# Edge-feature aggregation in round 0: fp32 one-hot matmuls straight from the loaded edge rows, with the row offsets computed on GpSimd

A Trainium2 kernel in raw Bass, reviewed for correctness before it was run.

## The reference

~~~python
import numpy as np
import jax
import jax.numpy as jnp
def _softmax(x, axis=-1):
    return jax.nn.softmax(x, axis=axis)
def _gelu(x):
    return jax.nn.gelu(x, approximate=True)
def _silu(x):
    return jax.nn.silu(x)
def _sigmoid(x):
    return jax.nn.sigmoid(x)
def _layernorm(x, axis=-1, eps=1e-05):
    m = jnp.mean(x, axis=axis, keepdims=True)
    v = jnp.var(x, axis=axis, keepdims=True)
    return (x - m) / jnp.sqrt(v + eps)
def _scatter_add(tgt, idx, src, axis=0):
    return tgt.at[idx].add(src)
def _segment_sum(src, seg, n):
    return jax.ops.segment_sum(src, seg, n)
kernel_name = 'mk_gnn_resnorm_d2_gnn_r8_7a89f3'
def setup_inputs(seed: int=0):
    np.random.seed(seed)
    _w = jnp.asarray
    def _rec_inputs():
        import jax
        import jax.numpy as jnp
        _gk = jax.random.key(seed)
        x = -0.000202 + 1 * jax.random.normal(jax.random.fold_in(_gk, 1), (12500, 64), jnp.float32)
        src = jax.random.randint(jax.random.fold_in(_gk, 2), (400000,), 0, 12500, jnp.int32)
        dst = jnp.minimum((12500 * jax.random.uniform(jax.random.fold_in(_gk, 3), (400000,)) ** 2.0).astype(jnp.int32), 99999)
        _o = jnp.argsort(dst, stable=True)
        src = src[_o]
        dst = dst[_o]
        edge_attr_64 = -5.16925e-05 + 1.00005 * jax.random.normal(jax.random.fold_in(_gk, 12), (400000, 64), jnp.float32)
        return (x, src, dst, edge_attr_64)
    x, src, dst, edge_attr_64 = _rec_inputs()
    def _L0_gnn_setup():
        import jax, jax.numpy as jnp
        import numpy as np
        N, E, D_IN, D_OUT = (12500, 100000, 64, 64)
        key = jax.random.key(seed)
        k_x, k_s, k_d, k_w1, k_b1, k_w2, k_b2 = jax.random.split(key, 7)
        x = jax.random.normal(k_x, (N, D_IN), dtype=jnp.float32)
        src = jax.random.randint(k_s, (E,), 0, N, dtype=jnp.int32)
        dst = jax.random.randint(k_d, (E,), 0, N, dtype=jnp.int32)
        s1 = 1.0 / np.sqrt(2 * D_IN)
        W_fc = jax.random.uniform(k_w1, (2 * D_IN, D_OUT), minval=-s1, maxval=s1, dtype=jnp.float32)
        b_fc = jax.random.uniform(k_b1, (D_OUT,), minval=-s1, maxval=s1, dtype=jnp.float32)
        s2 = 1.0 / np.sqrt(D_IN)
        W_res = jax.random.uniform(k_w2, (D_IN, D_OUT), minval=-s2, maxval=s2, dtype=jnp.float32)
        b_res = jax.random.uniform(k_b2, (D_OUT,), minval=-s2, maxval=s2, dtype=jnp.float32)
        return {'x': x, 'src': src, 'dst': dst, 'W_fc': W_fc, 'b_fc': b_fc, 'W_res': W_res, 'b_res': b_res}
    _L0_gnn_all = _L0_gnn_setup()
    _L0_gnn_in = {k: v for k, v in _L0_gnn_all.items() if k in ('W_fc', 'b_fc', 'W_res', 'b_res')}
    del _L0_gnn_all
    def _L1_gnn_setup():
        import jax, jax.numpy as jnp
        import numpy as np
        N_NODES = 12500
        N_EDGES = 200000
        D = 64
        def _general_conv(x, edge_attr, src, dst, Wm, bm, We, be, Ws, bs):
            msg = x[src] @ Wm + bm + edge_attr @ We + be
            agg = jax.ops.segment_sum(msg, dst, num_segments=x.shape[0])
            return agg + x @ Ws + bs
        key = jax.random.key(seed)
        ks = jax.random.split(key, 16)
        s = 1.0 / np.sqrt(D)
        x = jax.random.normal(ks[0], (N_NODES, D), dtype=jnp.float32)
        edge_index = jax.random.randint(ks[1], (2, N_EDGES), 0, N_NODES, dtype=jnp.int64)
        edge_attr = jax.random.normal(ks[2], (N_EDGES, D), dtype=jnp.float32)
        p = {}
        names = ['Wm1', 'We1', 'Ws1', 'Wm2', 'We2', 'Ws2']
        for i, n in enumerate(names):
            p[n] = jax.random.normal(ks[3 + i], (D, D), dtype=jnp.float32) * s
        for n in ['bm1', 'be1', 'bs1', 'bm2', 'be2', 'bs2']:
            p[n] = jnp.zeros((D,), dtype=jnp.float32)
        return {'x': x, 'edge_index': edge_index, 'edge_attr': edge_attr, **p}
    _L1_gnn_all = _L1_gnn_setup()
    _L1_gnn_in = {k: v for k, v in _L1_gnn_all.items() if k in ('Wm1', 'bm1', 'We1', 'be1', 'Ws1', 'bs1', 'Wm2', 'bm2', 'We2', 'be2', 'Ws2', 'bs2')}
    del _L1_gnn_all
    return {'x': x, 'src': src, 'dst': dst, 'edge_attr_64': edge_attr_64, 'L0_gnn_W_fc': _L0_gnn_in['W_fc'], 'L0_gnn_b_fc': _L0_gnn_in['b_fc'], 'L0_gnn_W_res': _L0_gnn_in['W_res'], 'L0_gnn_b_res': _L0_gnn_in['b_res'], 'L1_gnn_Wm1': _L1_gnn_in['Wm1'], 'L1_gnn_bm1': _L1_gnn_in['bm1'], 'L1_gnn_We1': _L1_gnn_in['We1'], 'L1_gnn_be1': _L1_gnn_in['be1'], 'L1_gnn_Ws1': _L1_gnn_in['Ws1'], 'L1_gnn_bs1': _L1_gnn_in['bs1'], 'L1_gnn_Wm2': _L1_gnn_in['Wm2'], 'L1_gnn_bm2': _L1_gnn_in['bm2'], 'L1_gnn_We2': _L1_gnn_in['We2'], 'L1_gnn_be2': _L1_gnn_in['be2'], 'L1_gnn_Ws2': _L1_gnn_in['Ws2'], 'L1_gnn_bs2': _L1_gnn_in['bs2']}
def reference(x, src, dst, edge_attr_64, L0_gnn_W_fc, L0_gnn_b_fc, L0_gnn_W_res, L0_gnn_b_res, L1_gnn_Wm1, L1_gnn_bm1, L1_gnn_We1, L1_gnn_be1, L1_gnn_Ws1, L1_gnn_bs1, L1_gnn_Wm2, L1_gnn_bm2, L1_gnn_We2, L1_gnn_be2, L1_gnn_Ws2, L1_gnn_bs2):
    import jax
    import jax.numpy as jnp
    def _L0_gnn_ref(x, src, dst, W_fc, b_fc, W_res, b_res):
        import jax, jax.numpy as jnp
        import numpy as np
        N, E, D_IN, D_OUT = (12500, 100000, 64, 64)
        n = x.shape[0]
        agg = jax.ops.segment_sum(x[src], dst, num_segments=n)
        deg = jax.ops.segment_sum(jnp.ones_like(dst, dtype=x.dtype), dst, num_segments=n)
        mean = agg / jnp.maximum(deg, 1.0)[:, None]
        h = jnp.concatenate([x, mean], axis=-1) @ W_fc + b_fc
        h = jax.nn.relu(h)
        h = h + x @ W_res + b_res
        return h
    def _L1_gnn_ref(x, edge_index, edge_attr, Wm1, bm1, We1, be1, Ws1, bs1, Wm2, bm2, We2, be2, Ws2, bs2):
        import jax, jax.numpy as jnp
        import numpy as np
        N_NODES = 12500
        N_EDGES = 200000
        D = 64
        def _general_conv(x, edge_attr, src, dst, Wm, bm, We, be, Ws, bs):
            msg = x[src] @ Wm + bm + edge_attr @ We + be
            agg = jax.ops.segment_sum(msg, dst, num_segments=x.shape[0])
            return agg + x @ Ws + bs
        src, dst = (edge_index[0], edge_index[1])
        h = _general_conv(x, edge_attr, src, dst, Wm1, bm1, We1, be1, Ws1, bs1)
        h = jax.nn.relu(h)
        out = _general_conv(h, edge_attr, src, dst, Wm2, bm2, We2, be2, Ws2, bs2)
        return out
    edge_index = jnp.stack([src, dst])
    x = _layernorm(x + _L0_gnn_ref(x, src, dst, L0_gnn_W_fc, L0_gnn_b_fc, L0_gnn_W_res, L0_gnn_b_res), axis=-1)
    x = _layernorm(x + _L1_gnn_ref(x, edge_index, edge_attr_64, L1_gnn_Wm1, L1_gnn_bm1, L1_gnn_We1, L1_gnn_be1, L1_gnn_Ws1, L1_gnn_bs1, L1_gnn_Wm2, L1_gnn_bm2, L1_gnn_We2, L1_gnn_be2, L1_gnn_Ws2, L1_gnn_bs2), axis=-1)
    return x
_drawn_inputs = setup_inputs
def setup_inputs(seed=0):
    import zlib
    import numpy as np
    out = dict(_drawn_inputs(seed))
    spreads = {'L1_gnn_bm1': (0.0, 0.1),
     'L1_gnn_be1': (0.0, 0.1),
     'L1_gnn_bs1': (0.0, 0.62),
     'L1_gnn_bm2': (0.0, 0.363),
     'L1_gnn_be2': (0.0, 0.325),
     'L1_gnn_bs2': (0.0, 0.8)}
    factors = {}
    for name, (base, spread) in spreads.items():
        noise = np.random.default_rng([zlib.crc32(name.encode()), seed]).standard_normal(out[name].shape)
        drawn = base * np.exp(spread * noise) if base else spread * noise
        out[name] = jnp.asarray(drawn.astype(out[name].dtype))
    for name, factor in factors.items():
        out[name] = (out[name] * factor).astype(out[name].dtype)
    return out
~~~

## The kernel before

This version passed the check below.

Parts that the change does not touch are left out, as marked.

~~~python
from contextlib import ExitStack
import concourse.bass as bass
from concourse import mybir
F32 = mybir.dt.float32
F16 = mybir.dt.float16
BF16 = mybir.dt.bfloat16
I32 = mybir.dt.int32
I16 = mybir.dt.int16
ALU = mybir.AluOpType
ACT = mybir.ActivationFunctionType
ENG = mybir.EngineType
AX = mybir.AxisListType
P = 128
EPS = 1e-5
WD = 4
N_NODES, N_EDGES = 12500, 400000
BLOCKS = -(-N_NODES // P)
REGIONS = ((4, 3), (6, 2), (28, 1))
WPB = P // WD
def regions():
    found, step = [], 0
    for n, (b, k) in enumerate(REGIONS):
# ... lines 23 to 37 left out
def gnn_program(nc, step_c, x, src, dst, edge_attr, W_fc, b_fc, W_res, b_res,
                Wm1, bm1, We1, be1, Ws1, bs1, Wm2, bm2, We2, be2, Ws2, bs2, out):
    N, D = x.shape
    E = src.shape[0]
    assert (N, E) == (N_NODES, N_EDGES)
    T = E // P
    FULL, REST = N // P, N % P
    NPAD = BLOCKS * P
    B0 = REGIONS[0][0]
    DB = BLOCKS - B0
    ITERS = DB // 2
    D0 = B0 * P
    REG, CSTEPS = regions()
    CG = -(-CSTEPS // P)
    HIS = BLOCKS
    WIN = HIS * WD
    HALF = HIS // 2
    G = 8
    SG = -(-(T + BLOCKS - 1) // P)
    SPAD = SG * P
    BESIDE = DB * G
    TP, TC = 125, T // 125
    EG = 5
    GROUPS = T // EG
    EB = 8
    LAG = 3
    ESTEPS = -(-(GROUPS + BLOCKS - 1) // EB) * EB
    ES = -(-(ESTEPS + 1) // P)
    NB = 7
    NITER = BLOCKS // NB
    F1 = D + 1
    FAR = 1.0e6
    NEVER = 1 << 14
    CW = CG * P
    PIECES = 8
    HB, RING = 4, 8
    YW = BLOCKS * 3 * D // 2
    UNION = 2 * CW + RING * (P + WIN) // 2
    PATH = SPAD + 2 * ES * P + P
    MORE = (SPAD - BESIDE) // (2 * G)
    BG, BC = -(-SG // 4), -(-CG // 4)
    BE = -(-TC // 4)
# ... lines 80 to 84 left out
    with ctx:
        def sb(name, shape, dt=F32):
            return ctx.enter_context(nc.sbuf_tensor(name, shape, dt))
        def sem(name):
            return ctx.enter_context(nc.semaphore(name))
        def sems(name, n):
            return [sem(f"{name}{i}") for i in range(n)]
        x_pad = nc.dram_tensor("x_pad", [NPAD, D], F32).ap()
        x1_tab = nc.dram_tensor("x1_tab", [NPAD, D], F32).ap()
        y_tab = nc.dram_tensor("y_tab", [NPAD, 3 * D], BF16).ap()
        a_dram = [nc.dram_tensor(f"a_dram{j}", [ITERS, 2, P, HALF * P], F16).ap() for j in range(2)]
        left_dram = nc.dram_tensor("left_dram", [T, P], F32).ap()
        last_dram = nc.dram_tensor("last_dram", [T], I32).ap()
        need_dram = nc.dram_tensor("need_dram", [T], F32).ap()
        path_dram = nc.dram_tensor("path_dram", [PATH], I16).ap()
        base_dram = nc.dram_tensor("base_dram", [ES * P], F32).ap()
        acc = sb("acc", [P, BLOCKS, D])
        early = sb("early", [P, YW])
        msg = sb("msg", [P, 2 * G, 3 * D], BF16)
        abuf = sb("abuf", [P, 2, HIS * P], F16)
        union = sb("union", [P, UNION])
        code_g = sb("code_g", [P, SPAD], F16)
        src_g = sb("src_g", [P, SPAD], I16)
        path = sb("path", [1, G + PATH], I16)
        base_e = sb("base_e", [P, ES * P])
        ident = sb("ident", [P, P])
        lane16 = sb("lane16", [P, WIN], F16)
        lanef = sb("lanef", [P, P])
        epst = sb("epst", [P, 1])
        zpad = sb("zpad", [P - REST, D])
        idx = sb("idx", [P, 2 * G], I32)
        hot_g = sb("hot_g", [P, 2 * G, P], F16)
        part_d = sb("part_d", [P, 2, D])
        step_no = sb("step_no", [P, SG])
        sc = sb("sc", [P, 2, CG])
        small = sb("small", [P, 19, CG])
        gidx = sb("gidx", [P, 3, CG], I32)
        rdeg = sb("rdeg", [P, BLOCKS])
        w_in = sb("w_in", [F1, 2, D])
        w_ys = sb("w_ys", [F1, 3, 2, D])
        w_e = sb("w_e", [D, 2, D])
        bme = sb("bme", [P, 2, 2, D])
        mean = sb("mean", [P, NB])
        sdev = sb("sdev", [P, NB])
        ps = ctx.enter_context(nc.psum_tensor("ps", [P, 8, 512], F32))
# ... lines 130 to 139 left out
        TW = TC * P
# ... lines 141 to 149 left out
        leave16, taken16 = (af[:, 0:T].bitcast(I16)[:, k * T:(k + 1) * T] for k in range(2))
        hits = easf[:, 0:T].bitcast(F16)[:, 0:T]
        ones_g, leave_e = easf[:, T:T + GROUPS], easf[:, 2 * T:2 * T + GROUPS].bitcast(I16)[:, 0:GROUPS]
        rows_gd, rows_gs = af[:, 0:SPAD], af[:, SPAD:2 * SPAD].bitcast(I32)
        rows_ct = af[:, 2 * SPAD:2 * SPAD + CW].bitcast(I32)
        before_ct = af[:, 2 * SPAD:2 * SPAD + CW]
        rows_cd, rows_cs = code_h.bitcast(I32), code_l.bitcast(I32)
        at = [0]
        def carve(n):
            at[0] += n
            assert at[0] <= HIS * P
            return af[:, at[0] - n:at[0]]
        dst_e = carve(EG * GROUPS).rearrange("p (g j) -> p g j", j=EG)
        dst_rows = carve(TW)[0:TP, :]
        feats = union[:, 0:EB * EG * D].rearrange("p (s j d) -> p s j d", s=EB, d=D)
        rests = union[:, EB * EG * D:2 * EB * EG * D].rearrange("p (s j d) -> p s j d", s=EB, d=D)
        EPW = -(-EG * 3 * F1 // 2)
        parts = [union[:, 2 * EB * EG * D + h * EPW:2 * EB * EG * D + (h + 1) * EPW].bitcast(BF16)[:, 0:EG * 3 * F1]
                 for h in range(EB)]
        assert 2 * EB * EG * D + EB * EPW <= UNION
        parts4 = [v.rearrange("p (j c d) -> p j c d", c=3, d=F1) for v in parts]
        hot_e = carve(EB * EG * P // 2).bitcast(F16).rearrange("p (s j c) -> p s j c", s=EB, c=P)
        NEXT = 4 * NB * D + 2 * NB * P
        nrows = [af[:, c:c + NB * D].rearrange("p (b d) -> p b d", d=D) for c in (0, NEXT)]
        feat = af[:, NB * D:2 * NB * D].rearrange("p (b d) -> p b d", d=D)
        t2 = af[:, 2 * NB * D:3 * NB * D].rearrange("p (b d) -> p b d", d=D)
        xT = af[0:F1, 3 * NB * D:3 * NB * D + NB * P]
        eT = af[0:D, 3 * NB * D + NB * P:3 * NB * D + 2 * NB * P]
        ecopy = af[:, 3 * NB * D + 2 * NB * P:4 * NB * D + 2 * NB * P].rearrange("p (b d) -> p b d", d=D)
        regs = smallf[:, 11 * CG:11 * CG + 64]
        trT = sb("trT", [64, P], I16)[:, :]
        trF = sb("trF", [64, P])[:, :]
        mu, root = smallf[:, 0:BLOCKS], smallf[:, 4 * CG:4 * CG + BLOCKS]
        s_const = sem("s_const")
        s_v = sem("s_v")
        s_zero = sem("s_zero")
        s_w = sem("s_w")
        s_ld = sems("s_ld", 4)
        s_st = sems("s_st", 3)
        s_bc = sems("s_bc", 2)
        s_lde = sem("s_lde")
        s_xpad = sem("s_xpad")
        s_g = sems("s_g", 5)
        s_pt = sem("s_pt")
        s_pc = sem("s_pc")
        s_path = sem("s_path")
        s_path_in = sem("s_path_in")
        e_in = sems("e_in", EB)
        e_one = sems("e_one", EB)
        e_rem = sems("e_rem", EB)
        e_two = sems("e_two", EB)
        e_three = sems("e_three", EB)
        e_hot = sems("e_hot", EB)
        e_mm = sems("e_mm", EB)
        e_add = sem("e_add")
        made = sem("made")
        stepped = sem("stepped")
        evacd = sem("evacd")
        b_used = sems("b_used", 2)
        b_red = sems("b_red", 2)
        stored = sems("stored", 2)
        a_in = [sems(f"a_in{j}_", 2) for j in range(2)]
        a_used = [sems(f"a_used{j}_", 2) for j in range(2)]
        d_red = sems("d_red", 2)
        staged = [sems(f"staged{r}_", 2) for r in range(3)]
        claimed = sem("claimed")
        gathered = [sems(f"gathered{r}_", 2) for r in range(3)]
        marked = [sems(f"marked{r}_", 2) for r in range(3)]
        gsum = [sems(f"gsum{r}_", 2) for r in range(3)]
        gred = [sems(f"gred{r}_", 2) for r in range(3)]
        s_add = sems("s_add", 3)
        round_done = sem("round_done")
        n_in = sem("n_in")
# ... lines 223 to 237 left out
        START = 20
        NV, FEAT, NT, NC = (5, 18, 9), (0, 11, 1), (2, 5, 3), (1, 4, 2)
        vb = [START + NITER * sum(NV[:r]) for r in range(4)]
        tb = [NITER * sum(NT[:r]) for r in range(4)]
        cb = [NITER * sum(NC[:r]) for r in range(4)]
        def load(engine, frm, n, top, skip=G):
            _, v = nc.values_load_multi_w_load_instructions(
                path[0:1, bass.ds(frm + skip, n)], engines=(engine,), min_val=0, max_val=top,
                skip_runtime_bounds_check_because="clamped to this range when the path was made")
            return v
        def flat(v):
            return v.rearrange("p b d -> p (b d)")
        @block.vector
        def _(dve):
            V = nc.vector
            count = [0]
            def step(ins, name=None):
                count[0] += 1
                ins.then_inc(s_v, 1)
                dve.wait_ge(s_v, count[0])
                if name:
                    mark[name] = count[0]
            V.memset(path[0:1, 0:G], 0).then_inc(s_zero, 1)
            V.memset(w_ys[D:F1, :, :, :], 0.0).then_inc(s_zero, 1)
            dve.sem_inc(e_add, EB)
            for free in [*d_red, *b_red, *(y for z in gred for y in z), *s_add]:
# ... lines 264 to 377 left out
            for r in range(3):
                V.memset(xT[D:F1, :], 1.0).then_inc(s_ones, 1)
                with dve.Fori(0, NITER // 2) as pair:
                    for half in range(2):
# ... lines 382 to 432 left out
                def g_add(it, j, before):
                    bs = load(ENG.DVE, (it * 2 + j) * G, G, BLOCKS - 1)
                    dve.wait_ge(gsum[r][j], it + 2)
                    for k in range(G):
                        to = flat(acc[:, bass.ds(bs[k], 1), :])
                        V.tensor_tensor(to, to, ps[:, 6 + j, k * D:(k + 1) * D], ALU.add).then_inc(s_add[r], 1)
                        dve.wait_ge(s_add[r], before + (k + 1))
                    dve.sem_inc(gred[r][j], 1)
                if r == 0:
                    step(V.memset(ps[:, 4, :], 0.0))
                    step(V.memset(ps[:, 7, :], 0.0), "zeros")
                    for b0, blocks, K, s0 in REG:
                        with dve.Fori(0, blocks // 2) as i:
                            for j in range(2):
                                it = i + b0 // 2
                                g_mark(it, j)
                                for q in range(WPB * K):
# ... lines 450 to 456 left out
                                    if q % HB == HB - 1:
                                        last.then_inc(made, 1)
                                    part, odd = divmod(q - 8 * K, 2 * K)
                                    if part < 0 or odd or part > G + 2:
# ... lines 461 to 494 left out
                if r:
                    with dve.Fori(0, ITERS) as i:
                        for j in range(2):
# ... lines 498 to 502 left out
                            before = i * (2 * (G + 1)) + (1 + j * (G + 1))
                            to = flat(acc[:, bass.ds(i * 2 + (B0 + j), 1), :])
                            V.tensor_tensor(to, to, part_d[:, j, :], ALU.add).then_inc(s_add[r], 1)
                            dve.wait_ge(s_add[r], before + 1)
                            g_add(i, j, before + 1)
                more = load(ENG.DVE, PATH - P, 1, MORE)[0]
                with dve.If(more > 0):
                    with dve.Fori(0, more) as i:
                        for j in range(2):
                            g_mark(i + ITERS, j)
                            g_add(i + ITERS, j, i * (2 * G) + (1 + DB * (G + 1) + (0 if r else G + 2) + j * G))
                dve.sem_inc(round_done, 1)
                if r:
                    continue
                dve.wait_ge(s_lde, 16)
                step(V.tensor_copy(dst_rows, dst_rows.bitcast(I32)), "dst_e")
                dve.wait_ge(s_pc, 1 + 2 * BG + 2 * BC + BE)
                step(V.memset(eas[:, :, :], 0.0))
                for v in parts4:
                    step(V.memset(v[:, :, :, D:F1], 0.0))
                    step(V.memset(v[:, :, 0, D:F1], 1.0), "ones_e")
                step(V.memset(ps[:, EB - LAG:EB, 0:F1], 0.0), "zeros_e")
                with dve.Fori(0, ESTEPS // EB) as i:
                    grp = load(ENG.DVE, i * EB + (SPAD + ES * P), EB, GROUPS - 1)
                    bs = load(ENG.DVE, i * EB + SPAD, EB, BLOCKS - 1, skip=G - LAG)
                    for h in range(EB):
                        dve.wait_ge(e_mm[h], i + 1)
                        V.scalar_tensor_tensor(hot_e[:, h, :, :],
                                               flat(dst_e[:, bass.ds(grp[h], 1), :]).unsqueeze(2).to_broadcast([P, EG, P]),
                                               base_e[:, bass.ds(i * EB + h, 1)],
                                               lane16[:, 0:P].unsqueeze(1).to_broadcast([P, EG, P]),
                                               ALU.subtract, ALU.is_equal).then_inc(e_hot[h], 1)
                        if h % 2:
                            dve.wait_ge(e_two[h], i + 1)
                            V.tensor_tensor(parts4[h][:, :, 2, 0:D], rests[:, h, :, :], parts4[h][:, :, 1, 0:D],
                                            ALU.subtract).then_inc(e_three[h], 1)
                        b = (h - LAG) % EB
                        dve.wait_ge(e_mm[b], i + (2 if h >= LAG else 1))
                        dve.wait_ge(e_add, i * EB + (h + EB))
                        to = flat(eas[:, bass.ds(bs[h], 1), :])
                        V.tensor_tensor(to, to, ps[:, b, 0:F1], ALU.add).then_inc(e_add, 1)
                last = load(ENG.DVE, SPAD + ESTEPS - LAG, LAG, BLOCKS - 1)
                for k in range(LAG):
                    dve.wait_ge(e_mm[EB - LAG + k], ESTEPS // EB + 1)
                    dve.wait_ge(e_add, ESTEPS + k + EB)
                    to = flat(eas[:, bass.ds(last[k], 1), :])
                    V.tensor_tensor(to, to, ps[:, EB - LAG + k, 0:F1], ALU.add).then_inc(e_add, 1)
                dve.wait_ge(e_add, ESTEPS + LAG + EB)
                step(V.tensor_scalar(rdeg[:, :], eas[:, :, D], 1.0, None, ALU.max))
                step(V.reciprocal(rdeg[:, :], rdeg[:, :]))
                dve.sem_inc(round_done, 1)
            fin = [0]
            def last_step(ins):
# ... lines 556 to 581 left out
        def _(pe):
# ... lines 583 to 586 left out
            def prepare(first, end):
                for n in range(first, end):
                    ready, items = jobs[n]
                    pe.wait_ge(s_v, ready)
                    if n >= 4:
                        pe.wait_ge(s_pc, n - 3)
                    for c, (frm, m, k, _) in enumerate(items):
                        last = pe.transpose(ps[0:m, n % 4, c * P:c * P + k], frm, ident[0:k, 0:k])
                    last.then_inc(s_pt, 1)
            prepare(0, len(jobs) - BE)
            for r in range(3):
# ... lines 598 to 603 left out
                with pe.Fori(0, NITER // 2) as pair:
                    for half in range(2):
# ... lines 606 to 625 left out
                        if r == 1:
                            for b in range(NB):
                                last = nc.tensor.matmul(both(b), xT[:, b * P:(b + 1) * P],
                                                        w_in[:, :, :].rearrange("f c d -> f (c d)"), start=True, stop=True)
                            last.then_inc(n_t, 1)
                        if r:
                            pe.wait_ge(n_v, i * NV[r] + (FEAT[r] + vb[r]))
# ... lines 633 to 640 left out
                        else:
                            for b in range(NB):
                                last = nc.tensor.matmul(both(b)[:, 0:D], xT[0:D, b * P:(b + 1) * P],
                                                        w_ys[0:D, 0, 0, :], start=True, stop=True)
                        last.then_inc(n_t, 1)
                pe.wait_ge(n_v, vb[r + 1])
                def g_multiply(it, j):
# ... lines 648 to 650 left out
                    for k in range(G):
                        s = j * G + k
                        for c in range(3):
                            last = nc.tensor.matmul(ps[:, 6 + j, k * D:(k + 1) * D], hot_g[:, s, :],
                                                    msg[:, s, c * D:(c + 1) * D], start=c == 0, stop=c == 2)
                    last.then_inc(gsum[r][j], 1)
                def dense(buffer, bank, h0, h1):
                    for hi in range(h0, h1):
# ... lines 659 to 661 left out
                if r == 0:
                    pe.wait_ge(s_v, mark["zeros"])
                    for b0, blocks, K, s0 in REG:
                        with pe.Fori(0, blocks // 2) as i:
                            for j in range(2):
                                it = i + b0 // 2
                                for q in range(WPB * K):
# ... lines 669 to 683 left out
                                    last = dense(1 - j, 5 - j, HIS * (piece - 1) // PIECES, HIS * piece // PIECES)
                                last.then_inc(b_used[1 - j], 1)
                                g_multiply(it, j)
                    pe.wait_ge(b_red[1], ITERS + 1)
                    pe.wait_ge(evacd, DB * WPB + 3)
                    dense(1, 5, 0, HIS).then_inc(b_used[1], 1)
                if r:
                    with pe.Fori(0, ITERS) as i:
                        for j in range(2):
                            pe.wait_ge(d_red[j], i + (1 + (r - 1) * ITERS))
# ... lines 694 to 696 left out
                            g_multiply(i, j)
                more = load(ENG.PE, PATH - P, 1, MORE)[0]
                with pe.If(more > 0):
                    with pe.Fori(0, more) as i:
                        for j in range(2):
                            g_multiply(i + ITERS, j)
                if r == 0:
                    prepare(len(jobs) - BE, len(jobs))
                    pe.wait_ge(s_pc, len(jobs))
                    pe.wait_ge(s_v, mark["zeros_e"])
                    with pe.Fori(0, ESTEPS // EB) as i:
                        for h in range(EB):
                            pe.wait_ge(e_three[h], i + 1)
                            pe.wait_ge(e_hot[h], i + 1)
                            pe.wait_ge(e_add, i * EB + (h + LAG + 1))
                            for j in range(EG):
                                for c in range(3):
                                    last = nc.tensor.matmul(ps[:, h, 0:F1], hot_e[:, h, j, :], parts4[h][:, j, c, :],
                                                            start=j == c == 0, stop=(j, c) == (EG - 1, 2))
                            last.then_inc(e_mm[h], 1)
        @block.gpsimd
        def _(pool):
            for free in e_rem:
                pool.sem_inc(free, 1)
            pool.memset(zpad[:, :], 0.0).then_inc(s_const, 1)
            pool.memset(ident[:, :], 0.0).then_inc(s_const, 1)
            pool.iota(step_no[:, :], [[P, SG]], base=0, channel_multiplier=1,
                      allow_small_or_imprecise_dtypes=True).then_inc(s_const, 1)
            pool.iota(lane16[:, :], [[1, WIN]], base=0, channel_multiplier=0,
                      allow_small_or_imprecise_dtypes=True).then_inc(s_const, 1)
            pool.iota(lanef[:, :], [[1, P]], base=0, channel_multiplier=0,
                      allow_small_or_imprecise_dtypes=True).then_inc(s_const, 1)
            pool.memset(epst[:, :], EPS).then_inc(s_const, 1)
            pool.wait_ge(s_const, 2)
            pool.affine_select(out=ident[:, :], in_=ident[:, :], compare_op=ALU.not_equal, fill=1.0,
                               base=0, pattern=[[-1, P]], channel_multiplier=1).then_inc(s_const, 1)
            tiles = lambda a: a.rearrange("(t e) -> t e", e=P)
            single = lambda a: a.rearrange("(e o) -> e o", o=1)
            def fetch(rows, table, which, cols, done):
                for g in range(cols):
                    pool.indirect_dma_start(rows[:, g * P:(g + 1) * P], None, table, bass.IndirectOffsetOnAxis(
                        ap=gidx[:, which, g:g + 1], axis=0)).then_inc(done, 16)
            pool.wait_ge(s_v, mark["c_tile"])
            fetch(rows_ct, tiles(dst), 1, CG, s_g[2])
            pool.wait_ge(s_v, mark["c_idx"])
            fetch(rows_cd, single(dst), 2, CG, s_g[3])
            fetch(rows_cs, single(src), 2, CG, s_g[4])
            pool.wait_ge(s_v, mark["g_idx"])
            pool.wait_ge(s_st[0], 16)
            fetch(rows_gd, left_dram, 0, SG, s_g[0])
            fetch(rows_gs, tiles(src), 0, SG, s_g[1])
            for r in range(3):
                pool.wait_ge(y_st, 16 * NITER * (r + 1))
                def g_fetch(it, j):
                    pool.wait_ge(staged[r][j], it + 1)
                    pool.sem_inc(claimed, 1)
                    for k in range(G):
                        s = j * G + k
                        pool.indirect_dma_start(msg[:, s, :], None, y_tab, bass.IndirectOffsetOnAxis(
                            ap=idx[:, s:s + 1], axis=0)).then_inc(gathered[r][j], 16)
                with pool.Fori(0, ITERS) as i:
                    for j in range(2):
                        g_fetch(i, j)
                more = load(ENG.Pool, PATH - P, 1, MORE)[0]
                with pool.If(more > 0):
                    with pool.Fori(0, more) as i:
                        for j in range(2):
                            g_fetch(i + ITERS, j)
                if r == 0:
                    with pool.Fori(0, ESTEPS // EB) as i:
                        for t in range(EB + 2):
                            if t < EB:
                                pool.wait_ge(e_one[t], i + 1)
                                nc.gpsimd.tensor_tensor(rests[:, t, :, :], feats[:, t, :, :], parts4[t][:, :, 0, 0:D],
                                                        ALU.subtract).then_inc(e_rem[t], 1)
                            h = t - 2
                            if h >= 0 and h % 2 == 0:
                                pool.wait_ge(e_two[h], i + 1)
                                nc.gpsimd.tensor_tensor(parts4[h][:, :, 2, 0:D], rests[:, h, :, :],
                                                        parts4[h][:, :, 1, 0:D], ALU.subtract).then_inc(e_three[h], 1)
        @block.scalar
        def _(act):
            A = nc.scalar
            act.sem_inc(evacd, 3)
            def prepare(first, end):
                for n in range(first, end):
                    act.wait_ge(s_pt, n + 1)
                    if n == 0:
                        A.activation(trT, ps[0:64, 0, 0:P], ACT.Copy)
                        last = A.activation(trF, ps[0:64, 0, 0:P], ACT.Copy)
                    else:
                        for c, (_, m, k, to) in enumerate(jobs[n][1]):
                            last = A.activation(to, ps[0:m, n % 4, c * P:c * P + k], ACT.Copy)
                    last.then_inc(s_pc, 1)
            prepare(0, len(jobs) - BE)
            for r in range(3):
                if r:
                    act.wait_ge(round_done, r + 1)
                else:
                    act.wait_ge(s_v, mark["prepared"])
                    act.wait_ge(s_xpad, 32)
                if r == 2:
                    act.wait_ge(x1_st, 16 * NITER)
                rows = (x_pad, x_pad, x1_tab)[r].rearrange("(b p) d -> p b d", p=P)
                with act.Fori(0, NITER // 2) as pair:
                    for half in range(2):
                        i = pair * 2 + half
                        act.wait_ge(n_v, i * NV[r] + (vb[r] - NV[r]))
                        act.sem_inc(e_turn, 1)
                        act.dma_start(nrows[half], rows[:, bass.ds(i * NB, NB), :]).then_inc(n_in, 16)
                        def turned(to, k):
                            return A.activation(to, ps[0:D, k:k + 2, :].rearrange("p k c -> p (k c)")[:, 0:NB * P], ACT.Copy)
                        if r:
                            A.activation(ecopy, eas[:, bass.ds(i * NB, NB), 0:D], ACT.Copy).then_inc(n_eas[r - 1], 1)
                            act.wait_ge(n_t, i * NT[r] + (1 + tb[r]))
                            turned(eT, 4).then_inc(n_c, 1)
# ... lines 813 to 829 left out
                else:
                    act.wait_ge(n_v, vb[1])
                    for b0, blocks, K, s0 in REG:
                        with act.Fori(0, blocks // 2) as i:
                            for j in range(2):
                                g_stage(i + b0 // 2, j)
                                act.wait_ge(stored[j], i * 16 + 16 * (b0 // 2 + 1))
                                act.wait_ge(b_used[j], i + (b0 // 2 + 1 + j))
                                act.sem_inc(e_turn, 1)
                                for w in range(0, WPB, 2):
                                    act.wait_ge(stepped, i * (2 * WPB * K) + ((j * WPB + w + 2) * K + s0 + HB + 1))
                                    A.activation(abuf[:, j, :].rearrange("p (h w d) -> p w h d", w=WPB, d=WD)
                                                 [:, w:w + 2, :, :],
                                                 ps[:, w % 4:w % 4 + 2, 0:WIN].rearrange("p w (h d) -> p w h d", d=WD),
                                                 ACT.Copy).then_inc(evacd, 2)
                more = load(ENG.Activation, PATH - P, 1, MORE)[0]
                with act.If(more > 0):
                    with act.Fori(0, more) as i:
                        for j in range(2):
                            g_stage(i + ITERS, j)
                if r == 0:
                    prepare(len(jobs) - BE, len(jobs))
                    act.wait_ge(s_v, mark["ones_e"])
                    with act.Fori(0, ESTEPS // EB) as i:
                        for t in range(EB + 1):
                            if t < EB:
                                act.wait_ge(e_mm[t], i + 1)
                                act.wait_ge(e_in[t], i * 16 + 16)
                                act.sem_inc(e_turn, 1)
                                A.activation(parts4[t][:, :, 0, 0:D], feats[:, t, :, :], ACT.Copy)\
                                    .then_inc(e_one[t], 1)
                            if t:
                                act.wait_ge(e_rem[t - 1], i + 2)
                                A.activation(parts4[t - 1][:, :, 1, 0:D], rests[:, t - 1, :, :], ACT.Copy)\
                                    .then_inc(e_two[t - 1], 1)
            act.wait_ge(s_fin, 5)
            A.activation(root, mu, ACT.Sqrt, bias=epst[:, :], scale=1.0 / D).then_inc(s_root, 1)
        @block.sync
        def _(sp):
            sp.dma_start(dtm[0], dst.rearrange("(p c) -> p c", p=TP)).then_inc(stored[0], 16)
            for k in (1, 2, 3):
                a, b = TW - k * P, TW - k * P + (TP - 1) * TW
                sp.dma_start(dtm[k][1:TP, :], dst[a:b].rearrange("(p c) -> p c", p=TP - 1))\
                  .then_inc(stored[1] if k == 1 else s_ld[k], 16)
                sp.dma_start(dtm[k][0:1, k * P:TW], dst[0:a].rearrange("(p c) -> p c", p=1)).then_inc(s_ld[k], 16)
            row = lambda a: a.rearrange("(a n) -> a n", a=1)
            loads = [(sc[:, :, :], step_c), (w_in[0:D, 0, :], W_fc[0:D, :]), (w_in[0:D, 1, :], W_res),
                     (w_in[D:F1, 0, :], row(b_fc)), (w_in[D:F1, 1, :], row(b_res)), (w_ys[0:D, 0, 0, :], W_fc[D:2 * D, :])]
            for c, (wm, we, s_, bm, be, bs) in enumerate(((Wm1, We1, Ws1, bm1, be1, bs1),
                                                          (Wm2, We2, Ws2, bm2, be2, bs2))):
                loads += [(w_ys[0:D, 1 + c, 0, :], wm), (w_e[:, c, :], we), (w_ys[0:D, 1 + c, 1, :], s_),
                          (w_ys[D:F1, 1 + c, 1, :], row(bs)), (bme[:, c, 0, :], row(bm).to_broadcast([P, D])),
                          (bme[:, c, 1, :], row(be).to_broadcast([P, D]))]
            assert len(loads) == LOADS
            sp.wait_ge(s_zero, 2)
# ... lines 885 to 888 left out
            sp.dma_start(x_pad[N:NPAD, :], zpad[:, :]).then_inc(s_xpad, 16)
            sp.wait_ge(s_v, mark["left"])
            sp.dma_start(last_dram.rearrange("(p t) -> p t", p=TP), lastt).then_inc(s_st[1], 16)
            sp.dma_start(need_dram.rearrange("(p t) -> p t", p=TP), needt).then_inc(s_st[2], 16)
            sp.dma_start(left_dram.rearrange("(p t) e -> p (t e)", p=TP), dtf[1]).then_inc(s_st[0], 16)
            for k in range(3):
                sp.wait_ge(s_st[k], 16)
            sp.dma_start(last_b, row(last_dram).to_broadcast([P, T])).then_inc(s_bc[0], 16)
            sp.dma_start(need_b, row(need_dram).to_broadcast([P, T])).then_inc(s_bc[1], 16)
            sp.wait_ge(s_pc, 1)
            for frm, to, cols in ((0, 0, SG), (32, SPAD + ES * P, ES), (40, SPAD, ES), (56, PATH - P, 1)):
                sp.dma_start(path_dram[to:to + cols * P].rearrange("(g p) -> g p", p=P), trT[frm:frm + cols, :])\
                  .then_inc(s_path, 16)
            sp.dma_start(base_dram.rearrange("(g p) -> g p", p=P), trF[48:48 + ES, :]).then_inc(s_path, 16)
            sp.wait_ge(s_path, 80)
            sp.dma_start(path[:, G:G + PATH], row(path_dram)).then_inc(s_path_in, 16)
            sp.dma_start(base_e[:, :], row(base_dram).to_broadcast([P, ES * P])).then_inc(s_path_in, 16)
            for r in range(3):
                if r:
                    sp.wait_ge(round_done, r + 1)
                else:
                    sp.wait_ge(s_v, mark["prepared"])
                with sp.Fori(0, NITER // 2) as pair:
                    for half in range(2):
# ... lines 913 to 920 left out
                        sp.dma_start(y_tab.rearrange("(b p) c -> p b c", p=P)[:, bass.ds(i * NB, NB), :],
                                     ycols[r][:, bass.ds(i * NB, NB), :]).then_inc(y_st, 16)
                sp.wait_ge(n_v, vb[r + 1])
                if r == 0:
                    for b0, blocks, K, s0 in REG:
                        with sp.Fori(0, blocks // 2) as i:
                            for j in range(2):
                                sp.wait_ge(evacd, i * (2 * WPB) + ((b0 + j + 1) * WPB + 3))
                                sp.sem_inc(sp_turn, 1)
                                sp.dma_start(a_dram[j][bass.ds(i + b0 // 2, 1), :, :, :]
                                             .rearrange("b u p c -> p (b u) c"),
                                             abuf[:, j, :].rearrange("p (u c) -> p u c", u=2)).then_inc(stored[j], 16)
                    sp.wait_ge(round_done, 1)
                    sp.dma_start(dst_rows.bitcast(I32), dst.rearrange("(p c) -> p c", p=TP)).then_inc(s_lde, 16)
                    sp.wait_ge(s_path_in, 32)
                    sp.wait_ge(s_pc, len(jobs))
                    ea = edge_attr.rearrange("(g p j) d -> g p (j d)", p=P, j=EG)
                    with sp.Fori(0, ESTEPS // EB) as i:
                        grp = load(ENG.SP, i * EB + (SPAD + ES * P), EB, GROUPS - 1)
                        for h in range(EB):
                            sp.wait_ge(e_rem[h], i + 1)
                            sp.sem_inc(sp_turn, 1)
                            sp.dma_start(feats[:, h, :, :].rearrange("p j d -> p (j d)"), ea[bass.ds(grp[h], 1), :, :].rearrange("g p c -> (g p) c"))\
                              .then_inc(e_in[h], 16)
                    continue
                with sp.Fori(0, ITERS) as i:
                    for j in range(2):
                        for u in range(2):
                            sp.wait_ge(a_used[j][u], i + (1 + (r - 1) * ITERS))
                            sp.sem_inc(sp_turn, 1)
                            sp.dma_start(abuf[:, j, u * HALF * P:(u + 1) * HALF * P],
                                         a_dram[j][bass.ds(i, 1), u, :, :].rearrange("b p c -> p (b c)"))\
                              .then_inc(a_in[j][u], 16)
            sp.wait_ge(y_st, 16 * NITER * 3)
            sp.wait_ge(s_fin, 7)
# ... lines 956 to 958 left out
CONSTS = 7
LOADS = 18
_INS = ['x', 'src', 'dst', 'edge_attr_64', 'L0_gnn_W_fc', 'L0_gnn_b_fc', 'L0_gnn_W_res', 'L0_gnn_b_res',
        'L1_gnn_Wm1', 'L1_gnn_bm1', 'L1_gnn_We1', 'L1_gnn_be1', 'L1_gnn_Ws1', 'L1_gnn_bs1',
        'L1_gnn_Wm2', 'L1_gnn_bm2', 'L1_gnn_We2', 'L1_gnn_be2', 'L1_gnn_Ws2', 'L1_gnn_bs2']
_OUTS = [((12500, 64), 'float32')]
def kernel(**inputs):
# ... lines 966 to 973 left out
    for name, a in arrays.items():
        args.append(nc.dram_tensor(name, a.shape, _mybir.dt.from_np(a.dtype), kind="ExternalInput").ap())
    for i, (shape, dtype) in enumerate(_OUTS):
        dt = _mybir.dt.from_np(_np.dtype(dtype))
        args.append(nc.dram_tensor(f"out_{i}_dram", shape, dt, kind="ExternalOutput").ap())
# ... lines 979 to 982 left out
~~~

## The change

The edge phase sums each group's edge features and degree into destination blocks with one-hot matmuls. This version drops the three-way bf16 split of the features and multiplies an fp32 one-hot by the fp32 rows as loaded. The degree comes from a constant half of the feature buffer whose first column in each tile is one. GpSimd computes destination minus base into `rel_e`, VectorE compares that with `lanef`, and ScalarE leaves the loop, so TensorE runs five matmuls per group instead of fifteen.

~~~diff
--- before.py
+++ after.py
@@ -106,8 +106,9 @@
         code_g = sb("code_g", [P, SPAD], F16)
         src_g = sb("src_g", [P, SPAD], I16)
         path = sb("path", [1, G + PATH], I16)
         base_e = sb("base_e", [P, ES * P])
+        rel_e = sb("rel_e", [P, EB, EG])
         ident = sb("ident", [P, P])
         lane16 = sb("lane16", [P, WIN], F16)
         lanef = sb("lanef", [P, P])
         epst = sb("epst", [P, 1])
@@ -160,16 +161,11 @@
             assert at[0] <= HIS * P
             return af[:, at[0] - n:at[0]]
         dst_e = carve(EG * GROUPS).rearrange("p (g j) -> p g j", j=EG)
         dst_rows = carve(TW)[0:TP, :]
-        feats = union[:, 0:EB * EG * D].rearrange("p (s j d) -> p s j d", s=EB, d=D)
-        rests = union[:, EB * EG * D:2 * EB * EG * D].rearrange("p (s j d) -> p s j d", s=EB, d=D)
-        EPW = -(-EG * 3 * F1 // 2)
-        parts = [union[:, 2 * EB * EG * D + h * EPW:2 * EB * EG * D + (h + 1) * EPW].bitcast(BF16)[:, 0:EG * 3 * F1]
-                 for h in range(EB)]
-        assert 2 * EB * EG * D + EB * EPW <= UNION
-        parts4 = [v.rearrange("p (j c d) -> p j c d", c=3, d=F1) for v in parts]
-        hot_e = carve(EB * EG * P // 2).bitcast(F16).rearrange("p (s j c) -> p s j c", s=EB, c=P)
+        feats = union[:, 0:2 * EB * EG * D].rearrange("p (s o c) -> p s o c", s=EB, o=2)
+        assert 2 * EB * EG * D <= UNION
+        hot_e = carve(EB * EG * P).rearrange("p (s j c) -> p s j c", s=EB, c=P)
         NEXT = 4 * NB * D + 2 * NB * P
         nrows = [af[:, c:c + NB * D].rearrange("p (b d) -> p b d", d=D) for c in (0, NEXT)]
         feat = af[:, NB * D:2 * NB * D].rearrange("p (b d) -> p b d", d=D)
         t2 = af[:, 2 * NB * D:3 * NB * D].rearrange("p (b d) -> p b d", d=D)
@@ -194,12 +190,9 @@
         s_pc = sem("s_pc")
         s_path = sem("s_path")
         s_path_in = sem("s_path_in")
         e_in = sems("e_in", EB)
-        e_one = sems("e_one", EB)
-        e_rem = sems("e_rem", EB)
-        e_two = sems("e_two", EB)
-        e_three = sems("e_three", EB)
+        e_rel = sems("e_rel", EB)
         e_hot = sems("e_hot", EB)
         e_mm = sems("e_mm", EB)
         e_add = sem("e_add")
         made = sem("made")
@@ -517,26 +510,21 @@
                 dve.wait_ge(s_lde, 16)
                 step(V.tensor_copy(dst_rows, dst_rows.bitcast(I32)), "dst_e")
                 dve.wait_ge(s_pc, 1 + 2 * BG + 2 * BC + BE)
                 step(V.memset(eas[:, :, :], 0.0))
-                for v in parts4:
-                    step(V.memset(v[:, :, :, D:F1], 0.0))
-                    step(V.memset(v[:, :, 0, D:F1], 1.0), "ones_e")
+                step(V.memset(feats[:, :, 1, :], 0.0))
+                step(V.memset(feats[:, :, 1, :].rearrange("p s (j d) -> p s j d", d=D)[:, :, :, 0:1], 1.0))
+                for free in e_hot:
+                    dve.sem_inc(free, 1)
                 step(V.memset(ps[:, EB - LAG:EB, 0:F1], 0.0), "zeros_e")
                 with dve.Fori(0, ESTEPS // EB) as i:
-                    grp = load(ENG.DVE, i * EB + (SPAD + ES * P), EB, GROUPS - 1)
                     bs = load(ENG.DVE, i * EB + SPAD, EB, BLOCKS - 1, skip=G - LAG)
                     for h in range(EB):
                         dve.wait_ge(e_mm[h], i + 1)
-                        V.scalar_tensor_tensor(hot_e[:, h, :, :],
-                                               flat(dst_e[:, bass.ds(grp[h], 1), :]).unsqueeze(2).to_broadcast([P, EG, P]),
-                                               base_e[:, bass.ds(i * EB + h, 1)],
-                                               lane16[:, 0:P].unsqueeze(1).to_broadcast([P, EG, P]),
-                                               ALU.subtract, ALU.is_equal).then_inc(e_hot[h], 1)
-                        if h % 2:
-                            dve.wait_ge(e_two[h], i + 1)
-                            V.tensor_tensor(parts4[h][:, :, 2, 0:D], rests[:, h, :, :], parts4[h][:, :, 1, 0:D],
-                                            ALU.subtract).then_inc(e_three[h], 1)
+                        dve.wait_ge(e_rel[h], i + 1)
+                        V.tensor_tensor(hot_e[:, h, :, :], rel_e[:, h, :].unsqueeze(2).to_broadcast([P, EG, P]),
+                                        lanef[:, :].unsqueeze(1).to_broadcast([P, EG, P]), ALU.is_equal)\
+                            .then_inc(e_hot[h], 1)
                         b = (h - LAG) % EB
                         dve.wait_ge(e_mm[b], i + (2 if h >= LAG else 1))
                         dve.wait_ge(e_add, i * EB + (h + EB))
                         to = flat(eas[:, bass.ds(bs[h], 1), :])
@@ -705,20 +693,18 @@
                     pe.wait_ge(s_pc, len(jobs))
                     pe.wait_ge(s_v, mark["zeros_e"])
                     with pe.Fori(0, ESTEPS // EB) as i:
                         for h in range(EB):
-                            pe.wait_ge(e_three[h], i + 1)
-                            pe.wait_ge(e_hot[h], i + 1)
+                            pe.wait_ge(e_in[h], i * 16 + 16)
+                            pe.wait_ge(e_hot[h], i + 2)
                             pe.wait_ge(e_add, i * EB + (h + LAG + 1))
                             for j in range(EG):
-                                for c in range(3):
-                                    last = nc.tensor.matmul(ps[:, h, 0:F1], hot_e[:, h, j, :], parts4[h][:, j, c, :],
-                                                            start=j == c == 0, stop=(j, c) == (EG - 1, 2))
+                                last = nc.tensor.matmul(ps[:, h, 0:2 * D], hot_e[:, h, j, :],
+                                                        feats[:, h, :, j * D:(j + 1) * D],
+                                                        start=j == 0, stop=j == EG - 1)
                             last.then_inc(e_mm[h], 1)
         @block.gpsimd
         def _(pool):
-            for free in e_rem:
-                pool.sem_inc(free, 1)
             pool.memset(zpad[:, :], 0.0).then_inc(s_const, 1)
             pool.memset(ident[:, :], 0.0).then_inc(s_const, 1)
             pool.iota(step_no[:, :], [[P, SG]], base=0, channel_multiplier=1,
                       allow_small_or_imprecise_dtypes=True).then_inc(s_const, 1)
@@ -762,19 +748,16 @@
                     with pool.Fori(0, more) as i:
                         for j in range(2):
                             g_fetch(i + ITERS, j)
                 if r == 0:
+                    pool.wait_ge(s_v, mark["zeros_e"])
                     with pool.Fori(0, ESTEPS // EB) as i:
-                        for t in range(EB + 2):
-                            if t < EB:
-                                pool.wait_ge(e_one[t], i + 1)
-                                nc.gpsimd.tensor_tensor(rests[:, t, :, :], feats[:, t, :, :], parts4[t][:, :, 0, 0:D],
-                                                        ALU.subtract).then_inc(e_rem[t], 1)
-                            h = t - 2
-                            if h >= 0 and h % 2 == 0:
-                                pool.wait_ge(e_two[h], i + 1)
-                                nc.gpsimd.tensor_tensor(parts4[h][:, :, 2, 0:D], rests[:, h, :, :],
-                                                        parts4[h][:, :, 1, 0:D], ALU.subtract).then_inc(e_three[h], 1)
+                        grp = load(ENG.Pool, i * EB + (SPAD + ES * P), EB, GROUPS - 1)
+                        for h in range(EB):
+                            pool.wait_ge(e_hot[h], i + 1)
+                            nc.gpsimd.tensor_tensor(rel_e[:, h, :], flat(dst_e[:, bass.ds(grp[h], 1), :]),
+                                                    base_e[:, bass.ds(i * EB + h, 1)].to_broadcast([P, EG]),
+                                                    ALU.subtract).then_inc(e_rel[h], 1)
         @block.scalar
         def _(act):
             A = nc.scalar
             act.sem_inc(evacd, 3)
@@ -848,21 +831,8 @@
                         for j in range(2):
                             g_stage(i + ITERS, j)
                 if r == 0:
                     prepare(len(jobs) - BE, len(jobs))
-                    act.wait_ge(s_v, mark["ones_e"])
-                    with act.Fori(0, ESTEPS // EB) as i:
-                        for t in range(EB + 1):
-                            if t < EB:
-                                act.wait_ge(e_mm[t], i + 1)
-                                act.wait_ge(e_in[t], i * 16 + 16)
-                                act.sem_inc(e_turn, 1)
-                                A.activation(parts4[t][:, :, 0, 0:D], feats[:, t, :, :], ACT.Copy)\
-                                    .then_inc(e_one[t], 1)
-                            if t:
-                                act.wait_ge(e_rem[t - 1], i + 2)
-                                A.activation(parts4[t - 1][:, :, 1, 0:D], rests[:, t - 1, :, :], ACT.Copy)\
-                                    .then_inc(e_two[t - 1], 1)
             act.wait_ge(s_fin, 5)
             A.activation(root, mu, ACT.Sqrt, bias=epst[:, :], scale=1.0 / D).then_inc(s_root, 1)
         @block.sync
         def _(sp):
@@ -937,11 +907,11 @@
                     ea = edge_attr.rearrange("(g p j) d -> g p (j d)", p=P, j=EG)
                     with sp.Fori(0, ESTEPS // EB) as i:
                         grp = load(ENG.SP, i * EB + (SPAD + ES * P), EB, GROUPS - 1)
                         for h in range(EB):
-                            sp.wait_ge(e_rem[h], i + 1)
+                            sp.wait_ge(e_mm[h], i + 1)
                             sp.sem_inc(sp_turn, 1)
-                            sp.dma_start(feats[:, h, :, :].rearrange("p j d -> p (j d)"), ea[bass.ds(grp[h], 1), :, :].rearrange("g p c -> (g p) c"))\
+                            sp.dma_start(feats[:, h, 0, :], ea[bass.ds(grp[h], 1), :, :].rearrange("g p c -> (g p) c"))\
                               .then_inc(e_in[h], 16)
                     continue
                 with sp.Fori(0, ITERS) as i:
                     for j in range(2):
~~~

## The check

The check is the build for the chip, then a run in the instruction-level simulator with its race detector on. The run must end, and the outputs must be finite and agree with the reference within bounds. The ways it can end:

A. it passes
B. a data race: two accesses to the same memory (SBUF, PSUM or DRAM) that nothing orders, a PSUM bank conflict among them
C. a semaphore race: a wait that different increments can meet, or an increment or clear that is not ordered with a wait and can change what the wait sees
D. deadlock or hang: instructions wait on each other for ever, whether the build finds the cycle, the simulator stops, or the run times out
E. NaN or inf turns up in an output or on the way
F. wrong values: finite, but they differ from the reference by more than the check allows
G. a read of memory that was never written or still holds another tile's data, or an access out of bounds
H. the build refuses the kernel: no space, an operand or instruction that the hardware rules do not allow, or a check of the builder such as low-precision accumulation
I. the chip stops the program with an error

## The review, before the run

Sizes used below: T = 3125, GROUPS = 625, BLOCKS = 98, ESTEPS = 728, so the edge loop has 91 trips of EB = 8.

**feats.** SP writes `feats[:, h, 0, :]` after `sp.wait_ge(e_mm[h], i + 1)`. The old waits `e_mm[h], i + 1` and `ESTEPS // EB + 1` imply that `e_mm` starts at one, in lines not shown. So trip i waits for the matmuls of trip i-1. PE reads after `pe.wait_ge(e_in[h], i * 16 + 16)`. Each slot has its own semaphore and one DMA in flight. SP has also waited for `round_done` and `s_pc`, so the earlier users of `union` are done.

**Constant half.** The two memsets of `feats[:, :, 1, :]` are `step`s before `"zeros_e"`, and PE waits for that mark. They run beside SP's first DMAs into `feats[:, h, 0, :]`. The bytes are disjoint, columns 320–639 against 0–319 of each 640-word slot. Only a detector working on bounding ranges would object.

**rel_e.** `e_hot` starts at one through `dve.sem_inc(free, 1)`. Pool's trip i waits for `i + 1`, meaning that VectorE finished reading trip i-1. VectorE waits for `e_rel[h] >= i + 1`, and Pool increments it once per trip. Safe.

**hot_e.** VectorE rewrites it after `e_mm[h] >= i + 1`. PE waits for `e_hot[h] >= i + 2`, one initial count plus i + 1 comparisons. Every `e_hot` increment comes from VectorE, and the first comparison follows Pool's wait on the initial one, so no foreign increment can satisfy a wait.

**PSUM.** Step n uses bank n % 8. Its previous contents, step n-8, are added at VectorE step n-5, which brings `e_add` to 8 + (n-5) + 1 = n + 4. PE waits for `i * EB + (h + LAG + 1)`, the same number. Banks 5–7 are zeroed for the first three adds. The write grows to 128 columns, inside one bank, and only 65 are read.

**Pool's other inputs.** `dst_e` is written by ScalarE and `base_e` by a DMA. VectorE, which read both before the change, is ordered after them, and Pool waits for VectorE's `mark["zeros_e"]`. When round 1 reuses `abuf`, VectorE has already waited on every `e_rel` and `e_mm` before it raises `round_done`.

**Progress.** At step n VectorE needs the matmuls of n-8 and n-3, and Pool's step n needs the comparison of n-8. PE at n-3 needs a comparison already issued and the adds through step n-8. No cycle exists. ScalarE now waits for `round_done` at 2, which VectorE raises without it. `e_turn` loses increments here, but no visible line waits on it.

**Space.** `carve` totals 3125 + 3200 + 5120 = 11445 of 12544 words. The larger `hot_e` still lies in the buffer-1 half of `abuf`, whose last store is a single DMA that the old `hot_e` also had to follow. `feats` takes 5120 words of `union`, where the old assert needed 9024. `rel_e` adds 160 bytes per partition, and the visible buffers stay near 200 KB. Semaphores fall in number.

**Values.** Edge g·640 + p·5 + j sits in column j·64 + d on both sides. The one at column 0 of the second half lands in output column 64, which is `eas[:, :, D]`. The offsets are small integers, or near 1e6 for the FAR base, and are exact in fp32. Both matmul operands are fp32, a combination the node matmuls already use.

**Least trust.** The matmul pairs a two-dimensional output `ps[:, h, 0:2 * D]` with a moving operand of shape [128, 2, 64]. The element counts agree and the order is right, but a builder that compares shapes literally would refuse it. Elsewhere the visible code flattens first, as in `rearrange("f c d -> f (c d)")`. The instruction takes a separate pattern for each operand, so acceptance is likelier.

Chances: A 82%, B 5%, C 2%, D 2%, E 1%, F 2%, G 1%, H 5%, I 0%.

Forecast: A

## The result

The version passed the check. It also gave the right result on a Trainium2 chip.

## Why

The check passed and a Trainium2 chip gave the right result. No earlier try and no run with a part left out is shown, so the reasons below come from reading the code.

**Feature slots.** The last reader of `feats` used to be GpSimd. It is now TensorE, and SP's wait changed with it, to `sp.wait_ge(e_mm[h], i + 1)`. Since `e_mm` starts at one, trip i's load into slot h waits for trip i-1's five matmuls on that slot. TensorE waits for `e_in[h]` at `i * 16 + 16`, the full count of the only load in flight on that semaphore. Keeping the `e_rem` semaphores and SP's old wait on them would have hung, because the GpSimd instruction that raised them each trip is gone (not run).

**The initial count on `e_hot`.** One semaphore now serves two waiters. VectorE raises each `e_hot[h]` once before the loop, so GpSimd can fill `rel_e` for the first time. GpSimd waits for `i + 1`, which after trip 0 means that the previous comparison has finished reading. TensorE waits for `i + 2`, which means this trip's comparison has finished writing. Two slips were close:
- TensorE left at `i + 1` would have been satisfied by the initial count and could read `hot_e` before it was written (not run).
- Without the initial count, GpSimd's first wait comes before its first `e_rel` increment, and VectorE's wait on `e_rel` comes before its first `e_hot` increment. Neither could start (not run).

**PSUM banks.** Number the steps n = 8i + h. The matmuls of step n reuse the bank of step n-8, which VectorE adds at step n-5. `e_add` starts at 8 and then reaches n + 4, exactly what `pe.wait_ge(e_add, i * EB + (h + LAG + 1))` asks. The `e_hot` wait orders this reuse as well: VectorE issues the comparison of step n after its own `e_add` wait for the adds through step n-2. The output of 128 fp32 columns fits in a 512-column bank, and each bank holds one accumulation group at a time.

**Degree column.** The zero and one memsets of `feats[:, :, 1, :]` are steps before `"zeros_e"`, and TensorE waits for that mark. They write columns 320–639 of each 640-word slot, while the loads write columns 0–319. The race detector accepted the two, which no visible wait orders. The first column of each 64-wide piece is one, so output column 64 counts edges. That is the column `eas[:, :, D]` from which `rdeg` is made. The `0:F1` read drops the other 63.

**GpSimd's new inputs.** GpSimd did not read `dst_e` or `base_e` in the edge loop before. The added `pool.wait_ge(s_v, mark["zeros_e"])` places it after VectorE's wait on `s_pc`, which covers ScalarE's writes to `dst_e`. GpSimd reads nothing that it wrote itself here, so no ordering between its cores is needed for its reads.

**Operands.** TensorE takes `feats[:, h, :, j * D:(j + 1) * D]`, of shape [128, 2, 64], against an output of 128 columns. The build accepted it. Both operands are fp32, so the three bf16 parts are no longer needed. The results stayed within the bounds.

**Not settled.** The starting value of `e_mm` and the wait that covers `base_e` are inferred, since neither is in the lines shown. The error margin is not shown, nor is any timing, so whether the change is faster is open.

## On a chip

A simulator pass leaves open how the fp32 matmuls round on silicon and whether real timing exposes a missing wait; the Trainium skill's PSUM page says that two engines on one bank and quadrant at once raise an error and that colliding reads mostly return wrong data. Here the chip run gave the right result, which closes both for that run only.

## The review in hindsight

The forecast was right. The deciding step was counting each semaphore with its starting value: "one initial count plus i + 1 comparisons" for `e_hot`, and "brings `e_add` to 8 + (n-5) + 1 = n + 4" for the PSUM banks. The first gives the order for filling and reusing `rel_e` and for filling `hot_e`; the second is right, though TensorE's `e_hot` wait already implies that order.

The place given the least trust, the [128, 2, 64] moving operand against a two-dimensional output, turned out to be accepted. The doubt was fair, since no visible matmul had that pairing of shapes, and it was kept small. The concern about bounding ranges in the race detector was likewise answered by the pass.

One step is thinner than it reads. "VectorE, which read both before the change, is ordered after them" rests, for `base_e`, on the old version having passed. No visible VectorE line waits on `s_path_in`.

## What to carry to other kernels

When a stage is removed from a pipeline, find for every buffer the new last reader, and check that the writer's wait has moved to that reader's semaphore, or to one that is raised only after a wait on it. When one semaphore with an initial count serves two waiters, write out its value at trip 0 for each: the wait for "filled" in the same trip must not be met by the initial count and earlier trips' increments alone. When work moves to another engine, check that the new engine waits for every input that the old one was already ordered after.
